# A change to a kernel

A Trainium2 kernel in raw Bass. Each change is traced through the code before it is run; then its result is given, and at the end why.

## The inputs

From the reference program:

~~~python
kernel_name = 'mk_gnn_resnorm_d2_gnn_r8_989f23'
~~~

The reference program's inputs, by name, type and shape:

~~~text
x: float32 [12500, 64]
src: int32 [400000]
dst: int32 [400000]
edge_attr_64: float32 [400000, 64]
L0_gnn_W1_l: float32 [64, 64]
L0_gnn_b1_l: float32 [64]
L0_gnn_W1_r: float32 [64, 64]
L0_gnn_W2_l: float32 [64, 64]
L0_gnn_b2_l: float32 [64]
L0_gnn_W2_r: float32 [64, 64]
L1_gnn_Wq: float32 [64, 64]
L1_gnn_bq: float32 [64]
L1_gnn_Wk: float32 [64, 64]
L1_gnn_bk: float32 [64]
L1_gnn_We: float32 [64, 64]
L1_gnn_be: float32 [64]
L1_gnn_Wv: float32 [64, 64]
L1_gnn_bv: float32 [64]
~~~

## The kernel

This version passes the check below. Parts that the changes do not touch are left out, as marked.

~~~python
from contextlib import ExitStack
import numpy as np
import concourse.bass as bass
from concourse import mybir
F32 = mybir.dt.float32
BF16 = mybir.dt.bfloat16
F16 = mybir.dt.float16
I32 = mybir.dt.int32
ALU = mybir.AluOpType
ACT = mybir.ActivationFunctionType
AX = mybir.AxisListType.X
ENG = mybir.EngineType
P = 128
D = 64
HEADS = 4
HD = D // HEADS
K = 5
SLOTS = 5
SPLIT = 3
ROW = SPLIT * D
PAIRS = -(-K // 2)
CH = 7
SUBS = 5
# ... lines 24 to 30 stand in the diff
EPS = 1e-5
def program(nc, x, edges, dst, W1l, b1, W1r, W2l, b2, W2r, Wq, bq, Wk, bk, We, be, Wv, bv, edge_attr, out):
    N = x.shape[0]
    E = dst.shape[0]
    NB = -(-N // P)
    FULL = N // P
    REST = N - FULL * P
    GE = P * K
    G = E // GE
    TURNS = G // SLOTS
    BIG = TURNS // SUBS
    RING = SUBS * SLOTS
# ... lines 43 to 45 left out
    GC = TURNS
    GS = G - GC
    SUM_RING = SUBS * SUM_SLOTS
    ROWS = SUBS * W
    HALF = NB // 2
# ... lines 51 to 54 left out
    h_rows = nc.dram_tensor("h_rows", (NB * P, D), F32, kind="Internal").ap()
# ... lines 56 to 59 left out
    with ExitStack() as ctx:
# ... lines 61 to 64 left out
        def sem(name):
            return ctx.enter_context(nc.semaphore(name))
# ... lines 67 to 69 left out
        node_q = sb("node_q", [P, NB, ROW], BF16)
        degree = sb("degree", [P, NB], F32)
        src_ids = sb("src_ids", [P, RING, K], I32)
# ... lines 73 to 78 stand in the diff
        attr = sums_space[:, 0:at].rearrange("p (i f) -> p i f", i=EE_A)
        edge_space = sb("edge_space", [P, max(tiles_b, SLOTS) * K * D], F32)
        ee_out = (sums_space[:, at:at + tiles_a * K * D].rearrange("p (i f) -> p i f", i=tiles_a),
                  edge_space[:, 0:tiles_b * K * D].rearrange("p (i f) -> p i f", i=tiles_b))
        at += tiles_a * K * D
        counts = sums_space[:, at:at + NB * ROWS].rearrange("p (b r) -> p b r", b=NB)
        many = sums_space[:, at:at + NB * W]
        many16 = sums_space[:, at + NB * W:at + 3 * NB * W // 2].bitcast(F16)
        assert at + NB * ROWS <= NB * ROW // 2
        ee_in = edge_space[:, 0:SLOTS * K * D].rearrange("p (u k f) -> p u k f", u=SLOTS, k=K)
        hot = sb("hot", [P, SLOTS, K, P], BF16)
# ... lines 90 to 95 left out
        clipped = sb("clipped", [P, K * HEADS], F32)
        message = sb("message", [P, SLOTS, K, D], F32)
# ... lines 98 to 109 stand in the diff
            assert spare_at[0] <= SLOTS * K * D
            part = late[:, spare_at[0] - count:spare_at[0]]
            return part if dt == F32 else part.bitcast(dt)
        place, pair, offset, beyond = (spare(SUBS * K) for _ in range(4))
        place_i, block_i, ring_src = (spare(SUBS * K, I32) for _ in range(3))
# ... lines 115 to 117 left out
        rows = spare(D + 1)
        at = EE_A * 2 * PAIRS * D + tiles_a * K * D + NB * ROWS
# ... lines 120 to 123 left out
        at = SLOTS * K * P
# ... lines 125 to 165 left out
        at = 3 * (G + 1)
        irow = later[:, at:at + 4 * G].bitcast(I32).rearrange("p (m g) -> p m g", m=4)
        at += 4 * G
        before = later[:, at:at + G + 1].bitcast(I32)
# ... lines 170 to 172 left out
        before_s = later[:, at:at + GS + 1].bitcast(I32)
# ... lines 174 to 179 left out
        assert at + 2 * GC <= NB * 2 * D
        table = sb("table", [1, G + 8], I32)
        tables = attention_space[0:1].bitcast(I32)
        sum_table, counted_table = tables[:, 0:GS + 8], tables[:, GS + 8:GS + 8 + GC]
        assert GS + 8 + GC <= K * P // 2 + K * D
        ps_sum = psum("ps_sum", [P, 512])
        ps_t = psum("ps_t", [P, 1024])
        ps_e = psum("ps_e", [P, 512])
        ps_hot32 = psum("ps_hot32", [P, 512])
        ps_hot = ps_hot32[:].bitcast(BF16)
# ... lines 190 to 196 stand in the diff
        ps_counts = (ps_kv[:, 0:HALF * W], ps_kv[:, 512:512 + HALF * W])
        ps_windows = (ps_kv[:, 0:SUBS * (D + 1)].rearrange("p (s f) -> p s f", s=SUBS),
# ... lines 199 to 201 left out
        assert W * NB >= P
# ... lines 203 to 205 left out
        assert CH * P <= 896
        HALVES = ((0, 4), (4, CH))
        kvq_parts = [(0, 2, ps_kv[:, 0:512]), (2, 2, ps_kv[:, 512:1024]), (4, 2, ps_e[:]), (6, 1, ps_hot32[:])]
        assert sum(count for _, count, _ in kvq_parts) == CH
# ... lines 210 to 219 left out
        def two_use(kind, c, half):
            at = two_order.index((kind, c, half))
            first, end = HALVES[half]
# ... lines 223 to 242 left out
        def hold(engine):
            engine.nop(nofuse=True)
        class Pass:
            def __init__(self, name):
                self.got = [sem(f"{name}_got{u}") for u in range(SLOTS)]
# ... lines 248 to 253 stand in the diff
                    self.rows, self.row_hot, self.row_summed = (sem(f"{name}_{n}") for n in ("rows", "row_hot", "row_summed"))
                    self.o_got, self.o_hot, self.o_summed, self.o_added, self.o_step = (
# ... lines 256 to 262 stand in the diff
                    self.query = sem("att_query")
                    self.scored = sem("att_scored")
# ... lines 265 to 267 left out
        class Stage:
            def __init__(self, name, layer=False, table=False, norm=False):
# ... lines 270 to 274 left out
                if norm:
                    self.totalled, self.spread = sem(f"{name}_totalled"), sem(f"{name}_spread")
# ... lines 277 to 280 left out
        class Extra:
            def __init__(self):
                self.hot, self.hot_t, self.hot_c = sem("x_hot"), sem("x_hot_t"), sem("x_hot_c")
                self.query = sem("x_query")
                self.hot32, self.summed, self.added = sem("x_hot32"), sem("x_summed"), sem("x_added")
        sum_x, sum_h, att, extra = Pass("sx"), Pass("sh"), Pass("att"), Extra()
# ... lines 287 to 292 left out
        h_rows_v = h_rows.rearrange("(b p) f -> p b f", p=P)
# ... lines 294 to 297 left out
        def counted_words(engine, turn, n):
            _, words = nc.values_load_multi_w_load_instructions(
                counted_table[0:1, bass.ds(turn, n)],
# ... lines 301 to 320 stand in the diff
                b, 0, NB - 1, skip_runtime_bounds_check_because="blocks come from destinations below N, by the table")
        def over_features(a):
            return a.rearrange("p (i o) -> p i o", o=1).to_broadcast([P, CH, D])
        @block.sync
        def _(sp):
            first_sources = PARTS[0][1] * SUM_SLOTS
            sp.dma_start(src_ids[:, 0:first_sources, :], edges_v[:, GC:GC + first_sources, 0:K]).then_inc(ids_in, 16)
            dst_v = dst.rearrange("(q r e) -> q r e", q=TURNS, r=SLOTS)
            for first, end in ((0, WIDE), (WIDE, TURNS)):
                sp.dma_start(dst_all[first:end], dst_v[first:end]).then_inc(dst_landed, 16)
            for i, w in enumerate((W1l, W1r, W2l, W2r, Wk, Wv, Wq, We, We)):
                sp.dma_start(w_in[:, i, :], w).then_inc(w_landed, 16)
            for i, b in enumerate((bk, bv, bq)):
                sp.dma_start(wkvq[D:D + 1, i * D:(i + 1) * D], b.rearrange("(o d) -> o d", o=1)).then_inc(w_landed, 16)
            sp.dma_start(be_row[:, 0, :], be.rearrange("(o d) -> o d", o=1)).then_inc(w_landed, 16)
            for i, b in enumerate((b1, b2)):
                sp.dma_start(bias[:, i, :], b.rearrange("(o d) -> o d", o=1).to_broadcast([P, D])).then_inc(w_landed, 16)
            sp.wait_ge(be_ready, 1)
            sp.dma_start(be_dram.rearrange("s d -> (s d)").rearrange("(o f) -> o f", o=1), be_split[:].rearrange("o s d -> o (s d)")).then_inc(be_stored, 16)
            def store_rows(d, view, tile, parts):
                with sp.Fori(0, CHUNKS) as c:
                    sp.wait_ge(d.ready, c * parts + parts)
                    sp.dma_start(view[:, bass.ds(c * CH, CH), :], tile[:, bass.ds(c * CH, CH), :]).then_inc(d.stored, 16)
            def load_sources(part, ring, landed, slots, first_group):
                sp.wait_ge(ids_in, 16 * landed)
                first, end = PARTS[part]
                sp.dma_start(src_ids[:, first * slots:end * slots, :],
                             edges_v[:, bass.ds(ring * (SUBS * slots) + (first_group + first * slots), (end - first) * slots), 0:K]).then_inc(ids_in, 16)
            def load_destinations(first, count):
                sp.dma_start(dst_ids[:, bass.ds(first * K, count * K)].rearrange("p (g k) -> p g k", g=count),
                             edges_v[:, bass.ds(first, count), K:2 * K]).then_inc(dst_in, 16)
            def load_edges(ring, rings):
                load_destinations(ring * SUM_RING + GC, rings * SUM_RING)
                load_destinations(ring * SUBS, rings * SUBS)
                sp.dma_start(counted_src[:, bass.ds(ring * (SUBS * K), rings * SUBS * K)].rearrange("p (g k) -> p g k", g=rings * SUBS),
                             edges_v[:, bass.ds(ring * SUBS, rings * SUBS), 0:K]).then_inc(dst_in, 16)
            def load_attr(e, per):
                sp.dma_start(attr[:, 0:per, 0:K * D], attr_v[:, bass.ds(e, per), :]).then_inc(attr_in, 16)
            def feed_sums(p, phase, first_e, per):
                def refill(j, T, ring, rings, following, sources):
                    if following:
                        e = first_e + (T * SUBS + j + 1) * per
                        sp.wait_ge(ee_turned, e)
# ... lines 364 to 370 stand in the diff
                    sp.wait_ge(ee_turned, first_e)
                load_attr(first_e, per)
                with sp.Fori(0, BIG - 2) as T:
                    if not phase:
                        sp.wait_ge(dst_in, T * (16 * 3) + 16 * 3)
# ... lines 376 to 378 left out
                if not phase:
                    sp.wait_ge(dst_in, 16 * 3 * (BIG - 1))
                    sp.dma_start(dst_ids[:, G * K:].rearrange("p (g k) -> p g k", g=AHEAD), edges_v[:, 0:AHEAD, K:2 * K]).then_inc(dst_in, 16)
# ... lines 382 to 387 left out
            def feed_attention(p):
                sp.wait_ge(ee_stored, 16 * 2 * BIG * len(PARTS))
                def products(t):
                    for part, (first, end) in enumerate(PARTS):
                        sp.wait_ge(p.message, t * SLOTS + end)
                        sp.dma_start(ee_in[:, first:end].rearrange("p u k f -> p u (k f)"),
                                     ee_v[:, bass.ds(t * SLOTS + first, end - first), :]).then_inc(p.ee[part], 16)
# ... lines 395 to 403 left out
            sp.wait_ge(be_stored, 16)
            for i in range(2 * PAIRS):
                sp.dma_start(be_parts[0:SPLIT, i, :], be_dram).then_inc(be_landed, 16)
# ... lines 407 to 413 left out
            with sp.Fori(0, CHUNKS - 1) as c:
                sp.wait_ge(d_end.normed, c + 1)
                sp.dma_start(out_full[:, bass.ds(c * CH, CH), :], node_x[:, bass.ds(c * CH, CH), D:2 * D]).then_inc(d_end.stored, 16)
            sp.wait_ge(d_end.normed, CHUNKS)
            sp.dma_start(out_full[:, (CHUNKS - 1) * CH:FULL, :], node_x[:, (CHUNKS - 1) * CH:FULL, D:2 * D]).then_inc(d_end.stored, 16)
            sp.dma_start(out[FULL * P:N, :], node_x[0:REST, FULL, D:2 * D]).then_inc(d_end.stored, 16)
            sp.wait_ge(d_end.stored, 16 * (CHUNKS + 1))
        @block.gpsimd
        def _(pool):
# ... lines 423 to 434 left out
            def gather(p, through, phase, table_rows, into, width):
                def row_gather(into_slot, ids, got):
                    nc.gpsimd.indirect_dma_start(
                        out=into_slot, out_offset=None, in_=table_rows, in_offset=bass.IndirectOffsetOnAxis(ap=ids, axis=0),
                    ).then_inc(got, 16)
                def beyond_windows(T, j):
                    skipped, _, _, some = counted_words(ENG.Pool, T * SUBS + j, 1)[0]
                    with pool.If(some):
                        pool.wait_ge(p.number, T * NUMBERS + NUMBERS)
# ... lines 444 to 450 stand in the diff
                            if j == first:
# ... lines 452 to 458 stand in the diff
                                if first_slots_free and at == min(beyond_at):
# ... lines 460 to 466 stand in the diff
                elif phase:
                    with pool.Fori(0, BIG) as T:
                        ring(T, False, SUM_SLOTS)
                else:
                    ring(0, True, SUM_SLOTS)
                    with pool.Fori(1, BIG) as T:
                        ring(T, False, SUM_SLOTS)
# ... lines 474 to 477 left out
            def split_queries(c):
                raw, rest = raw_queries[:, c % 2], raw_queries[:, 2]
                into = node_q[:, c * CH:(c + 1) * CH, :]
                pool.wait_ge(d_kvq.read, c + 1)
                nc.gpsimd.tensor_copy(into[:, :, 0:D], raw).then_inc(split_step, 1)
                pool.wait_ge(split_step, 3 * c + 1)
                nc.gpsimd.tensor_tensor(rest, raw, into[:, :, 0:D], ALU.subtract).then_inc(split_step, 1)
                pool.wait_ge(split_step, 3 * c + 2)
                nc.gpsimd.tensor_copy(into[:, :, D:2 * D], rest).then_inc(split_step, 1)
# ... lines 487 to 495 stand in the diff
                    split_queries(c - 1)
            split_queries(CHUNKS - 1)
            pool.wait_ge(d_kvq.stored, 16 * CHUNKS)
            gather(att, att.message, 2, kv_rows, kv, 2 * D)
# ... lines 500 to 502 left out
        def _(pe):
# ... lines 504 to 510 left out
            last.then_inc(wT, 1)
            pe.wait_ge(w_ready, 1)
            pe.wait_ge(windows_ready, 1)
# ... lines 514 to 520 stand in the diff
                pe.wait_ge(attr_in, landed)
                pe.wait_ge(ee_copied, e + 1)
                for pair in range(PAIRS):
                    tp = nc.tensor.transpose(ps_t[:, pair * P:(pair + 1) * P], attr[:, i, pair * P:(pair + 1) * P], ident[:])
                tp.then_inc(ee_turned, 1)
            def edge_products(e):
                pe.wait_ge(ee_copied, e + 2)
                nc.tensor.matmul(ps_e[:, 0:PAIRS * P], ones16[:], be_parts[:].rearrange("p i d -> p (i d)"), start=True, stop=False)
                for pair in range(PAIRS):
                    mm = nc.tensor.matmul(ps_e[:, pair * P:(pair + 1) * P], attrT[:, pair, :], we2[:],
                                          start=False, stop=(pair == PAIRS - 1))
                mm.then_inc(ee_made, 1)
            def sum_pairs(p, phase, first_e, per, nodes, width, rows_there, there):
                assert per < SUM_SLOTS
                def count_tile(T, s, k):
                    i = T * (SUBS * K) + (s * K + k)
                    if k == 0:
                        pe.wait_ge(p.copied, T * SUBS + s + 1)
                    pe.wait_ge(p.pair_hot, i + 1)
                    for half, bank in enumerate(ps_counts):
                        mm = nc.tensor.matmul(bank, place_hot[:, k, :], pair_hot[:, k, half * HALF * W:(half + 1) * HALF * W],
                                              start=(k == 0), stop=(k == K - 1))
                    mm.then_inc(p.counted, 1)
                def count_rows(T, first, end):
                    if first == 0:
                        pe.wait_ge(p.copied, T * SUBS + SUBS + 1)
                        pe.wait_ge(rows_there, there)
                    for b in range(first, end):
                        mm = nc.tensor.matmul(ps_rows[:, 0:width], counts[:, b, :], nodes[:, b, D:D + width],
# ... lines 550 to 556 stand in the diff
                            mm = nc.tensor.matmul(to[:, s, 0:width], one_hots[0:ROWS, s, :], rows[0:ROWS, 0:width], start=True, stop=True)
                    mm.then_inc(p.row_summed, 1)
                def sum_beyond(T, s):
                    skipped, _, _, some = counted_words(ENG.PE, T * SUBS + s, 1)[0]
                    with pe.If(some):
                        pe.wait_ge(p.o_got, skipped * (16 * K) + 16 * K)
                        hold(pe)
                        with pe.Fori(0, NB) as b:
                            n = skipped * NB + b
# ... lines 566 to 591 stand in the diff
                                sum_beyond(T, beyond_at[at])
                            if at in blocks_at:
                                count_rows(T, *blocks_at[at])
                            e = first_e + t * per + u
                            if 0 < u <= per:
# ... lines 597 to 603 stand in the diff
                tp.then_inc(done, 1)
            def layer_one(d):
                def turn(c):
                    pe.wait_ge(d.meant, c + 1)
                    for half, (first, end, bank) in enumerate(one_banks[c % 2]):
                        if c >= 2:
                            pe.wait_ge(d.copied, 2 * (c - 2) + half + 1)
                        turn_blocks(node_x, c, first, end, bank, d.turned)
                def multiply(c):
                    to = one_products[c % 2]
# ... lines 614 to 616 left out
                    for i in range(CH):
                        mm = nc.tensor.matmul(to[:, i * D:(i + 1) * D], turned_rows[c % 2][:, i, :], w1[:], start=True, stop=True)
                    mm.then_inc(d.product, 1)
# ... lines 620 to 624 left out
            def layer_two(d, kvq):
                def turn(kind, c):
# ... lines 627 to 630 left out
                    for half, (first, end) in enumerate(HALVES):
                        at, bank = two_use(kind, c, half)
# ... lines 633 to 638 left out
                def multiply(c):
                    pe.wait_ge(d.copied, two_use("rows", c, 1)[0] + 1)
                    if c > 0:
                        pe.wait_ge(d.read, c)
                    for i in range(CH):
                        mm = nc.tensor.matmul(ps_q[:, i * D:(i + 1) * D], stageT[:, i, :], w2[:], start=True, stop=True)
                    mm.then_inc(d.product, 1)
                def keys_values_queries(c):
# ... lines 647 to 651 left out
                    for first, count, to in kvq_parts:
                        for i in range(count):
                            mm = nc.tensor.matmul(to[:, i * 3 * D:(i + 1) * 3 * D], stage[0:D + 1, first + i, :], wkvq[:],
                                                  start=True, stop=True)
                    mm.then_inc(kvq.product, 1)
# ... lines 657 to 673 left out
            def query_rows(to, turned, block_rows):
                for k in range(K):
                    for s in range(SPLIT):
                        mm = nc.tensor.matmul(to[:, k * D:(k + 1) * D], turned[:, k, :], block_rows[:, s * D:(s + 1) * D],
# ... lines 678 to 684 left out
            def sum_messages(to, one_hots, messages, done):
                for k in range(K):
                    mm = nc.tensor.matmul(to, one_hots[:, k, :], messages[:, k, :], start=(k == 0), stop=(k == K - 1))
                mm.then_inc(done, 1)
            def extra_queries(p, x, word, u):
                before, first, more = word
# ... lines 691 to 700 left out
            def extra_sums(x, word, u):
                before, first, more = word
# ... lines 703 to 706 left out
            def attend(p, x):
# ... lines 708 to 710 left out
                with pe.Fori(0, TURNS) as t:
                    words = group_words(ENG.PE, t, 1, SLOTS + 2)
# ... lines 713 to 732 left out
        def _(act):
# ... lines 734 to 754 left out
            def layer_two(d, kvq):
                def copy_part(kind, c):
                    for half, (first, end) in enumerate(HALVES):
                        at, bank = two_use(kind, c, half)
# ... lines 759 to 831 left out
            def extra_copies(word):
                before, first, more = word
# ... lines 834 to 842 left out
            words = group_words(ENG.Activation, 0, 0, 1)
# ... lines 844 to 847 left out
            with act.Fori(0, TURNS) as t:
                words = group_words(ENG.Activation, t, 0, SLOTS + 1)
# ... lines 850 to 864 left out
        def _(dve):
# ... lines 866 to 874 left out
            v.engine_nop().then_inc(att.scored, 1)
            for s in (ee_copied, ee_made, sum_x.x_added, sum_h.x_added):
                v.engine_nop().then_inc(s, 1)
# ... lines 878 to 885 stand in the diff
                    v.engine_nop().then_inc(one, 1)
            for _ in range(SLOTS - 1):
                v.engine_nop().then_inc(att.message, 1)
            v.memset(node_x[:, FULL, :], 0.0).then_inc(consts, 1)
# ... lines 890 to 896 stand in the diff
            v.memset(ones16[:], 1.0)
            v.memset(zeros16[:], 0.0)
            v.memset(be_parts[:], 0.0)
            st.link(v.memset(table[:], 0))
# ... lines 901 to 910 left out
            v.tensor_tensor(span[:, 1, :], span[:, 1, :], span[:, 4, :], ALU.bitwise_or).then_inc(span_ready, 1)
# ... lines 912 to 926 left out
            v.engine_nop().then_inc(w_ready, 1)
# ... lines 928 to 934 left out
            v.memset(sum_table, 0)
# ... lines 936 to 938 left out
            st.link(v.tensor_single_scalar(crow_i[:, 0, :], irow[:, 2, 0:GC], P - 1, ALU.bitwise_and))
            v.tensor_copy(window_row[:, 1, :], crow_i[:, 0, :])
            v.tensor_copy(window_row[:, 0, :], irow[:, 2, 0:GC]).then_inc(windows_ready, 1)
# ... lines 942 to 949 stand in the diff
            v.tensor_scalar(crow[:, 3, 0:GC], crow[:, 2, 0:GC], 1.0, float(NB - 1), ALU.add, ALU.min)
            st.link(v.tensor_tensor_scan(crow[:, 1, 1:GC + 1], srow[:, 0, 0:GC], crow[:, 0, 0:GC], 0.0, ALU.mult, ALU.add))
            st.link(v.scalar_tensor_tensor(crow[:, 4, 0:GC], crow[:, 1, 0:GC], float(1 << 15), crow[:, 0, 0:GC], ALU.mult, ALU.add))
            st.link(v.scalar_tensor_tensor(crow[:, 5, 0:GC], crow[:, 3, 0:GC], float(1 << 8), crow[:, 4, 0:GC], ALU.mult, ALU.add))
            st.link(v.scalar_tensor_tensor(crow[:, 6, 0:GC], crow[:, 2, 0:GC], 2.0, crow[:, 5, 0:GC], ALU.mult, ALU.add))
            v.tensor_copy(counted_table[:, 0:GC], crow[:, 6, 0:GC])
            st.link(v.tensor_copy(srow[:, 1, 0:G], irow[:, 0, :]))
            st.link(v.tensor_tensor_scan(srow[:, 2, 1:G + 1], srow[:, 0, 0:G], srow[:, 1, 0:G], 0.0, ALU.mult, ALU.add))
            st.link(v.tensor_copy(before, srow[:, 2, :]))
            v.tensor_copy(table[:, G + 1:G + 2], before[:, G:G + 1])
            v.tensor_tensor(table[:, 1:G + 1], before[:, 0:G], irow[:, 1, :], ALU.bitwise_or)
            dve.wait_ge(windows_spread, 1)
            v.tensor_copy(window, ps_e[:, 0:2 * GC].rearrange("p (m g) -> p m g", m=2)).then_inc(table_ready, 1)
# ... lines 963 to 967 left out
            def add_rows(b, sums, nodes, count_edges):
                if count_edges:
                    v.tensor_tensor(degree[:, bass.ds(b, 1)], degree[:, bass.ds(b, 1)], sums[:, D:D + 1], ALU.add)
                return v.tensor_tensor(nodes[:, bass.ds(b, 1), 0:D], nodes[:, bass.ds(b, 1), 0:D],
                                       sums[:, 0:D].rearrange("p (o f) -> p o f", o=1), ALU.add)
            def sum_one_hots(g, b, into, ready):
                v.scalar_tensor_tensor(into, dst_ids[:, bass.ds((g + GC) * K, K)].rearrange("p (k o) -> p k o", o=1).to_broadcast([P, K, P]),
                                       base[:, bass.ds(b, 1)], sum_columns.rearrange("p (o n) -> p o n", o=1).to_broadcast([P, K, P]),
                                       ALU.subtract, ALU.is_equal).then_inc(ready, 1)
# ... lines 977 to 997 left out
            def beyond_window(p, T, s, nodes, count_edges):
                skipped, _, _, some = counted_words(ENG.DVE, T * SUBS + s, 1)[0]
                with dve.If(some):
                    v.tensor_scalar(outside[:, 0, :], pair[:, s * K:(s + 1) * K], 4096.0, -1e6, ALU.is_lt, ALU.mult).then_inc(p.o_step, 1)
                    dve.wait_ge(p.o_step, skipped * 2 + 1)
                    v.tensor_tensor(outside[:, 1, :], outside[:, 0, :], dst_ids[:, bass.ds(T * (SUBS * K) + s * K, K)], ALU.add).then_inc(p.o_step, 1)
                    dve.wait_ge(p.o_step, skipped * 2 + 2)
                    hold(dve)
                    with dve.Fori(0, NB) as b:
                        n = skipped * NB + b
                        v.scalar_tensor_tensor(sum_hot_x, outside[:, 1, :].rearrange("p (k o) -> p k o", o=1).to_broadcast([P, K, P]),
                                               base[:, bass.ds(b, 1)], sum_columns.rearrange("p (o n) -> p o n", o=1).to_broadcast([P, K, P]),
                                               ALU.subtract, ALU.is_equal).then_inc(p.o_hot, 1)
                        dve.wait_ge(p.o_summed, n + 1)
                        add_rows(b, ps_further, nodes, count_edges).then_inc(p.o_added, 1)
                        dve.wait_ge(p.o_added, n + 2)
# ... lines 1014 to 1060 stand in the diff
                        hold(dve)
                        v.tensor_copy(node_h[:, bass.ds(T * ZEROED, ZEROED), 0:D], zero[:].rearrange("p (b f) -> p b f", b=1).to_broadcast([P, ZEROED, D]))
                        sum_ring(p, T, nodes, count_edges)
                    v.memset(node_h[:, (BIG - 1) * ZEROED:NB, 0:D], 0.0)
                    dve.wait_ge(dst_in, 16 * 3 * (BIG - 1) + 16)
                    sum_ring(p, BIG - 1, nodes, count_edges)
# ... lines 1067 to 1072 stand in the diff
            def centre(c, d):
                z = node_x[:, c * CH:(c + 1) * CH, D:2 * D]
                v.tensor_reduce(total[:, c % 2], z, AX, ALU.add).then_inc(d.totalled, 1)
                dve.wait_ge(d.totalled, c + 1)
                v.scalar_tensor_tensor(z, over_features(total[:, c % 2]), -1.0 / D, z, ALU.mult, ALU.add).then_inc(d.centred, 1)
            def variance(c, d, squared):
                of = var[:, c * CH:(c + 1) * CH]
                dve.wait_ge(d.squared, c + 1)
                v.tensor_reduce(of, squared, AX, ALU.add).then_inc(d.spread, 1)
                dve.wait_ge(d.spread, c + 1)
                v.tensor_scalar(of, of, 1.0 / D, EPS, ALU.mult, ALU.add).then_inc(d.var, 1)
            def inverse_root(c, d):
                dve.wait_ge(d.std, c + 1)
                of = std[:, c * CH:(c + 1) * CH]
                v.reciprocal(of, of).then_inc(d.rooted, 1)
            def products_in(bank):
# ... lines 1089 to 1096 stand in the diff
            for c in range(CHUNKS):
                mean(c, d_one, node_x)
# ... lines 1099 to 1102 left out
                dve.wait_ge(d_one.read, c + 1)
                v.tensor_scalar_max(h, h, 0.0).then_inc(d_one.ready, 1)
# ... lines 1105 to 1112 stand in the diff
                    dve.wait_ge(split_done, c - 1)
                for i, (first, count, part) in enumerate(kvq_parts):
# ... lines 1115 to 1120 left out
            for c in range(CHUNKS):
                z = node_x[:, c * CH:(c + 1) * CH, D:2 * D]
                dve.wait_ge(d_two.product, c + 1)
                v.tensor_tensor(z, z, products_in(ps_q), ALU.add).then_inc(d_two.read, 1)
# ... lines 1125 to 1152 left out
            def add_sums(b, sums):
                nodes = node_x[:, bass.ds(block_at(b), 1), D:2 * D]
                return v.tensor_tensor(nodes, nodes, sums.rearrange("p (o f) -> p o f", o=1), ALU.add)
            def extra_hots(word, g):
                before, first, more = word
# ... lines 1158 to 1163 left out
            def extra_sums(word, g):
                before, first, more = word
                with dve.If(more):
                    with dve.Fori(0, more) as j:
# ... lines 1168 to 1170 left out
                        dve.wait_ge(x.added, n + 1)
                        dve.wait_ge(x.summed, n + 1)
                        add_sums(b, ps_extra[:, 0:D]).then_inc(x.added, 1)
            words = group_words(ENG.DVE, 0, 0, 2)
# ... lines 1175 to 1177 left out
            with dve.Fori(0, TURNS) as t:
                words = group_words(ENG.DVE, t, 1, SLOTS + 3)
# ... lines 1180 to 1197 left out
            word = group_words(ENG.DVE, TURNS, 1, 1)[0]
# ... lines 1199 to 1204 left out
            word = group_words(ENG.DVE, TURNS, 0, 1)[0]
# ... lines 1206 to 1216 left out
def kernel(**inputs):
    import concourse.bacc as bacc
    from concourse.bass_utils import run_bass_kernel_spmd as run
    E = inputs["src"].shape[0]
# ... lines 1221 to 1228 left out
    for n, a in arrays.items():
        a = np.ascontiguousarray(a)
        feeds[f"in_{n}"] = a
        args.append(nc.dram_tensor(f"in_{n}", a.shape, mybir.dt.from_np(a.dtype), kind="ExternalInput").ap())
    shape = tuple(np.asarray(inputs["x"]).shape)
    args.append(nc.dram_tensor("out_0", shape, F32, kind="ExternalOutput").ap())
# ... lines 1235 to 1237 left out
~~~

## The check

Each version is built for the chip and then run in the instruction-level simulator with its race detector on. The run must end, and the outputs must be finite and agree with the reference within bounds. A version can fail by a data race, a semaphore race, a deadlock, NaN or inf, wrong values, a read of memory that it has not written, or a refusal by the build. The simulator fills memory that was never written with NaN and refuses most reads of bytes that still belong to an earlier tile. The race detector takes semaphore waits and drains, with what follows from them, as order. Queue order serves between TensorE's matmuls and transposes, except in the row-tile case below; on another engine it does not order a compute instruction's write after an earlier compute instruction's read, whatever the distance. It also counts as data races, when nothing orders them, two engines on one PSUM bank and 32-partition quadrant, reads included; two matmuls from different row tiles of one tiling mode into one bank and quadrant; and two Pool instructions in which different Q7 cores both read or both write the same 16 partitions, the cores being counted from each operand's start partition. A wait on an engine's compute instruction covers its earlier compute instructions. Most reads of SBUF or PSUM bytes last written under another tensor's name are refused, padding included.

## Change 1, to the kernel above

~~~diff
--- before.py
+++ after.py
@@ -24,7 +24,8 @@
 EE_A, EE_B = 3, 2
 AHEAD = 2
 SUM_SLOTS = SLOTS - 1
-HOTS = SUM_SLOTS - AHEAD
+BEHIND = 2
+FREE = SLOTS - 1
 W = 10
 NUMBERS = 4
 PARTS = ((0, 3), (3, 5))
@@ -73,6 +74,8 @@
         dst_ids = sb("dst_ids", [P, (G + AHEAD) * K], I32)
         counted_src = sb("counted_src", [P, GC * K], I32)
         kv = sb("kv", [P, SLOTS, K, 2 * D], F32)
+        kv_space = kv[:].rearrange("p u k f -> p (u k f)")
+        sum_rows = kv_space[:, 0:(SLOTS + 1) * K * (D + 1)].rearrange("p (u k f) -> p u k f", u=SLOTS + 1, k=K)
         tiles_a, tiles_b = ((end - first) * EE_A for first, end in PARTS)
         sums_space = node_q[:].rearrange("p b f -> p (b f)").bitcast(F32)
         at = EE_A * 2 * PAIRS * D
@@ -98,12 +101,13 @@
         def as_hots(tile, first):
             return tile[:, first:first + K * P].rearrange("p (k n) -> p k n", k=K)
         early, late = hot[:].rearrange("p u k n -> p (u k n)").bitcast(F32), message[:].rearrange("p u k d -> p (u k d)")
-        sum_hot = (as_hots(early, 0), as_hots(early, K * P))
-        sum_hot_x = as_hots(late, K * P)
-        row_hots = (as_hots(late, 0), sum_hot_x)
+        sum_hot = (as_hots(early, 0), as_hots(early, K * P), as_hots(late, 0), as_hots(late, K * P))
+        sum_hot_x = as_hots(kv_space, (SLOTS + 1) * K * (D + 1))
+        assert (SLOTS + 1) * K * (D + 1) + K * P <= SLOTS * K * 2 * D
         place_hot = early[:, 2 * K * P:].bitcast(BF16).rearrange("p (k n) -> p k n", k=K)
         between = sb("between", [P, K * NB * W // 2], F32)
         pair_hot = between[:].bitcast(BF16).rearrange("p (k n) -> p k n", k=K)
+        row_hots = (as_hots(between, 0), as_hots(between, K * P))
         spare_at = [2 * K * P]
         def spare(count, dt=F32):
             spare_at[0] += count
@@ -190,7 +194,7 @@
         ps_q = psum("ps_q", [P, 512])
         ps_kv = psum("ps_kv", [P, 1024])
         ps_query = (ps_q, ps_kv[:, 512:1024], ps_q, ps_kv[:, 512:1024], ps_e)
-        ps_main = (ps_sum, ps_q)
+        ps_main = [bank[:, half * (D + 1):(half + 1) * (D + 1)] for bank in (ps_sum, ps_q) for half in range(2)]
         ps_extra = ps_kv[:, 0:512]
         ps_further = ps_hot32[:, 0:D + 1]
         ps_rows = ps_kv[0:ROWS, 0:D + 1]
@@ -248,6 +252,7 @@
                 self.hot = sem(f"{name}_hot")
                 self.summed = sem(f"{name}_summed")
                 self.step = sem(f"{name}_step")
+                self.added = sem(f"{name}_added")
                 if name != "att":
                     self.x_hot, self.x_summed, self.x_added = (sem(f"{name}_x_{n}") for n in ("hot", "summed", "added"))
                     self.pair_hot, self.counted, self.copied = (sem(f"{name}_{n}") for n in ("pair_hot", "counted", "copied"))
@@ -256,7 +261,6 @@
                         sem(f"{name}_o_{n}") for n in ("got", "hot", "summed", "added", "step"))
                     self.number = sem(f"{name}_number")
                 else:
-                    self.added = sem("att_added")
                     self.ee = [sem(f"att_ee{i}") for i in range(len(PARTS))]
                     self.hot_t = sem("att_hot_t")
                     self.hot_c = sem("att_hot_c")
@@ -301,20 +305,26 @@
                 engines=[engine], min_val=0, max_val=2**31 - 1,
                 skip_runtime_bounds_check_because="any word is one of the table's, which are not negative")
             return [((w >> 15) & 127, (w >> 8) & 127, (w >> 1) & 127, w & 1) for w in words]
-        def group_words(engine, turn, ahead, n, of=table, slots=SLOTS):
+        def sum_words(engine, turn, ahead, n):
             _, words = nc.values_load_multi_w_load_instructions(
-                of[0:1, bass.ds(turn * slots + (1 - ahead), n)],
+                sum_table[0:1, bass.ds(turn * SUM_SLOTS + (BEHIND + 1 - ahead), n)],
+                engines=[engine], min_val=0, max_val=2**31 - 1,
+                skip_runtime_bounds_check_because="any word is one of the table's, which are not negative")
+            return [(w & 65535, (w >> 16) & 127, w >> 23) for w in words]
+        def group_words(engine, turn, ahead, n):
+            _, words = nc.values_load_multi_w_load_instructions(
+                table[0:1, bass.ds(turn * SLOTS + (1 - ahead), n)],
                 engines=[engine], min_val=0, max_val=2**31 - 1,
                 skip_runtime_bounds_check_because="any word is one of the table's, which are not negative")
             return [(w & 65535, (w >> 16) & 127, w >> 23) for w in words]
         tiles_at = {}
         for s in range(SUBS):
             for k in range(K):
-                tiles_at.setdefault(3 * s + k // 2, []).append((s, k))
-        copied_at = {3 * s + 2: s for s in range(SUBS)}
-        beyond_at = {3 * s + SUM_SLOTS: s for s in range(SUBS)}
-        first_rows = 3 * SUBS
-        spread = SUM_RING - first_rows
+                tiles_at.setdefault(3 * s + (1 if k < 2 else 2), []).append((s, k))
+        copied_at = {3 * s + 4: s for s in range(SUBS)}
+        beyond_at = {3 * s + SLOTS: s for s in range(SUBS)}
+        first_rows = 3 * SUBS + 1
+        spread = SUM_RING - 1 - first_rows
         blocks_at = {first_rows + i: (i * NB // spread, (i + 1) * NB // spread) for i in range(spread)}
         def block_at(b):
             return nc.s_assert_within(
@@ -364,7 +374,7 @@
                         load_attr(e, per)
                     for part, (_, end) in enumerate(PARTS):
                         if j + 1 == end:
-                            sp.wait_ge(p.hot, (T * SUBS + end) * SUM_SLOTS + 2 + HOTS)
+                            sp.wait_ge(p.summed, (T * SUBS + end) * SUM_SLOTS + FREE)
                             if sources:
                                 load_sources(part, ring, 2 * (phase * BIG + rings) + part, SUM_SLOTS, GC)
                 if phase:
@@ -444,7 +454,7 @@
                         pool.wait_ge(p.o_added, skipped * NB + 1)
                         hold(pool)
                         for k in range(K):
-                            row_gather(into[:, SUM_SLOTS, k, 0:width], ring_src[:, j * K + k:j * K + k + 1], p.o_got)
+                            row_gather(into[:, SLOTS, k, 0:width], ring_src[:, j * K + k:j * K + k + 1], p.o_got)
                 def ring(T, first_slots_free, slots):
                     for j in range(SUBS):
                         for part, (first, _) in enumerate(PARTS):
@@ -452,7 +462,7 @@
                                 pool.wait_ge(ids_in, T * (16 * len(PARTS)) + 16 * (phase * BIG * len(PARTS) + part + 1))
                         for u in range(slots):
                             at = j * slots + u
-                            if not (first_slots_free and j == 0):
+                            if not (first_slots_free and at < SLOTS):
                                 pool.wait_ge(through, T * (SUBS * slots) + at + 1)
                                 hold(pool)
                             if phase < 2 and at in beyond_at:
@@ -460,7 +470,7 @@
                                     pool.wait_ge(table_ready, 1)
                                 beyond_windows(T, beyond_at[at])
                             for k in range(K):
-                                row_gather(into[:, u, k, 0:width], src_ids[:, at, k:k + 1], p.got[u])
+                                row_gather(into[:, at % SLOTS, k, 0:width], src_ids[:, at, k:k + 1], p.got[at % SLOTS])
                 if phase == 2:
                     with pool.Fori(0, BIG) as T:
                         ring(T, False, SLOTS)
@@ -487,9 +497,9 @@
                 pool.wait_ge(split_step, 3 * c + 3)
                 nc.gpsimd.tensor_tensor(into[:, :, 2 * D:], rest, into[:, :, D:2 * D], ALU.subtract).then_inc(split_done, 1)
                 pool.wait_ge(split_done, c + 1)
-            gather(sum_x, sum_x.hot, 0, x, kv, D)
+            gather(sum_x, sum_x.summed, 0, x, sum_rows, D)
             pool.wait_ge(d_one.stored, 16 * CHUNKS)
-            gather(sum_h, sum_h.hot, 1, h_rows, kv, D)
+            gather(sum_h, sum_h.summed, 1, h_rows, sum_rows, D)
             for c in range(CHUNKS):
                 scale(c, d_two)
                 if c > 0:
@@ -514,7 +524,7 @@
             nc.tensor.matmul(ps_e[:, 0:2 * GC], srow[:, 0, 0:P], window_row.rearrange("p m g -> p (m g)"), start=True, stop=True).then_inc(windows_spread, 1)
             def sum_group(to, one_hots, u, done):
                 for k in range(K):
-                    mm = nc.tensor.matmul(to[:, 0:D + 1], one_hots[:, k, :], kv[:, u, k, 0:D + 1],
+                    mm = nc.tensor.matmul(to[:, 0:D + 1], one_hots[:, k, :], sum_rows[:, u, k, :],
                                           start=(k == 0), stop=(k == K - 1))
                 mm.then_inc(done, 1)
             def turn_attr(i, e, landed):
@@ -550,7 +560,7 @@
                                               start=(b == 0), stop=(b == NB - 1))
                     if end == NB:
                         mm.then_inc(p.rows, 1)
-                def sum_rows(T):
+                def sum_windows(T):
                     pe.wait_ge(p.row_hot, T + 1)
                     for to, one_hots in zip(ps_windows, row_hots):
                         for s in range(SUBS):
@@ -566,26 +576,26 @@
                             pe.wait_ge(p.o_added, n + 1)
                             pe.wait_ge(p.o_hot, n + 1)
                             hold(pe)
-                            sum_group(ps_further, sum_hot_x, SUM_SLOTS, p.o_summed)
+                            sum_group(ps_further, sum_hot_x, SLOTS, p.o_summed)
                 with pe.Fori(0, BIG) as T:
                     for j in range(SUBS):
                         t = T * SUBS + j
-                        words = group_words(ENG.PE, t, 0, SUM_SLOTS, sum_table, SUM_SLOTS)
+                        words = sum_words(ENG.PE, t, 0, SUM_SLOTS)
                         for u in range(SUM_SLOTS):
                             at = j * SUM_SLOTS + u
                             before, first, more = words[u]
                             g = t * SUM_SLOTS + u
-                            pe.wait_ge(p.got[u], t * (16 * K) + 16 * K)
-                            pe.wait_ge(p.hot, g + 1 + HOTS)
+                            pe.wait_ge(p.got[at % SLOTS], (T * (SUM_RING // SLOTS) + at // SLOTS) * (16 * K) + 16 * K)
+                            pe.wait_ge(p.hot, g + (1 if at % 2 else 2))
                             hold(pe)
-                            sum_group(ps_main[u % 2], sum_hot[u % 2], u, p.summed)
+                            sum_group(ps_main[at % 4], sum_hot[at % 4], at % SLOTS, p.summed)
                             with pe.If(more):
                                 with pe.Fori(0, more) as i:
                                     n = before + i
                                     pe.wait_ge(p.x_added, n + 1)
                                     pe.wait_ge(p.x_hot, n + 1)
                                     hold(pe)
-                                    sum_group(ps_further, sum_hot_x, u, p.x_summed)
+                                    sum_group(ps_further, sum_hot_x, at % SLOTS, p.x_summed)
                             for s, k in tiles_at.get(at, []):
                                 count_tile(T, s, k)
                             if at in beyond_at:
@@ -597,7 +607,7 @@
                                 edge_products(e - 1)
                             if u < per:
                                 turn_attr(u, e, t * 16 + 16 * (phase * TURNS + 1))
-                    sum_rows(T)
+                    sum_windows(T)
             def turn_blocks(nodes, c, first, end, bank, done, columns_of=slice(None)):
                 for i in range(first, end):
                     tp = nc.tensor.transpose(bank[:, (i - first) * P:(i - first + 1) * P], nodes[:, c * CH + i, columns_of], ident[:])
@@ -878,8 +888,8 @@
             v.engine_nop().then_inc(extra.added, 1)
             v.engine_nop().then_inc(extra.query, 1)
             for p in (sum_x, sum_h):
-                for _ in range(HOTS):
-                    v.engine_nop().then_inc(p.hot, 1)
+                for _ in range(FREE):
+                    v.engine_nop().then_inc(p.summed, 1)
                 for _ in range(K):
                     v.engine_nop().then_inc(p.counted, 1)
                 for one in (p.copied, p.rows, p.o_added):
@@ -890,7 +900,7 @@
             v.memset(node_x[:, 0:FULL, 0:D], 0.0)
             v.memset(degree[:], 0.0)
             v.memset(node_x1[:, :, 2 * D:], 1.0)
-            v.memset(kv[:, :, :, D:D + 1], 1.0)
+            v.memset(sum_rows[:, :, :, D:D + 1], 1.0)
             v.memset(zero[:], 0.0)
             v.memset(attr[:, :, K * D:], 0.0)
             v.memset(we2[:], 0.0)
@@ -942,8 +952,8 @@
             st.link(v.tensor_copy(srow_s[:, 1, 0:GS], irow[:, 0, GC:G]))
             st.link(v.tensor_tensor_scan(srow_s[:, 2, 1:GS + 1], srow[:, 0, 0:GS], srow_s[:, 1, 0:GS], 0.0, ALU.mult, ALU.add))
             st.link(v.tensor_copy(before_s, srow_s[:, 2, :]))
-            v.tensor_copy(sum_table[:, GS + 1:GS + 2], before_s[:, GS:GS + 1])
-            v.tensor_tensor(sum_table[:, 1:GS + 1], before_s[:, 0:GS], irow[:, 1, GC:G], ALU.bitwise_or)
+            v.tensor_copy(sum_table[:, GS + BEHIND + 1:GS + BEHIND + 2], before_s[:, GS:GS + 1])
+            v.tensor_tensor(sum_table[:, BEHIND + 1:GS + BEHIND + 1], before_s[:, 0:GS], irow[:, 1, GC:G], ALU.bitwise_or)
             st.link(v.tensor_single_scalar(crow_i[:, 1, :], irow[:, 2, 0:GC], 7, ALU.arith_shift_right))
             v.tensor_copy(crow[:, 2, 0:GC], crow_i[:, 1, :])
             st.link(v.tensor_copy(crow[:, 0, 0:GC], irow[:, 3, 0:GC]))
@@ -1014,47 +1024,60 @@
                         hold(dve)
             def add_windows(p, T, words, nodes, count_edges):
                 width = D + 1 if count_edges else D
+                dve.wait_ge(p.rows, T + 2)
+                v.tensor_copy(rows[0:ROWS, 0:width], ps_rows[:, 0:width])
                 for i, one_hots in enumerate(row_hots):
                     made = v.scalar_tensor_tensor(one_hots[0:ROWS], row_node[0:ROWS].rearrange("p (k o) -> p k o", o=1).to_broadcast([ROWS, SUBS, P]),
                                                   base[0:ROWS, i:i + 1], sum_columns[0:ROWS].rearrange("p (o n) -> p o n", o=1).to_broadcast([ROWS, SUBS, P]),
                                                   ALU.subtract, ALU.is_equal)
-                dve.wait_ge(p.rows, T + 2)
-                v.tensor_copy(rows[0:ROWS, 0:width], ps_rows[:, 0:width]).then_inc(p.row_hot, 1)
+                made.then_inc(p.row_hot, 1)
                 dve.wait_ge(p.row_summed, T + 1)
                 s = Steps(p.step, T * (2 * SUBS))
                 for sums, which in zip(ps_windows, (2, 1)):
                     for i in range(SUBS):
                         s.link(add_rows(block_at(words[i][which]), sums[:, i, :], nodes, count_edges))
                 hold(dve)
+            def further(p, word, g, nodes, count_edges):
+                before, first, more = word
+                with dve.If(more):
+                    with dve.Fori(0, more) as j:
+                        n = before + j
+                        b = block_at(first + j + 1)
+                        sum_one_hots(nc.s_assert_within(g, 0, GS - 1, skip_runtime_bounds_check_because="the table's first words are 0"),
+                                     b, sum_hot_x, p.x_hot)
+                        dve.wait_ge(p.x_summed, n + 1)
+                        add_rows(b, ps_further, nodes, count_edges).then_inc(p.x_added, 1)
+                        dve.wait_ge(p.x_added, n + 2)
+                        hold(dve)
+            def add_two(p, words, at, n, nodes, count_edges):
+                add_rows(block_at(words[0][1]), ps_main[at % 4], nodes, count_edges).then_inc(p.added, 1)
+                dve.wait_ge(p.added, n)
+                return add_rows(block_at(words[1][1]), ps_main[at % 4 + 1], nodes, count_edges)
             def sum_ring(p, T, nodes, count_edges):
                 ring_numbers(p, T)
                 for j in range(SUBS):
                     t = T * SUBS + j
-                    words = group_words(ENG.DVE, t, 0, SUM_SLOTS + 1, sum_table, SUM_SLOTS)
+                    words = sum_words(ENG.DVE, t, BEHIND + 1, SUM_SLOTS + 2 * BEHIND + 1)
                     for u in range(SUM_SLOTS):
                         at = j * SUM_SLOTS + u
-                        before, first, more = words[u]
                         g = t * SUM_SLOTS + u
-                        sum_one_hots(g + 1, block_at(words[u + 1][1]), sum_hot[(u + 1) % 2], p.hot)
-                        for s, k in tiles_at.get(at, []):
+                        dve.wait_ge(p.summed, g + (FREE + 1 - BEHIND))
+                        hold(dve)
+                        further(p, words[u + 1], g - BEHIND, nodes, count_edges)
+                        if at % 2:
+                            dve.wait_ge(p.hot, g + 1)
+                            add_two(p, words[u:u + 2], at - 3, T * (SUM_RING // 2) + at // 2 + 1, nodes, count_edges)
+                        sum_one_hots(g + BEHIND, block_at(words[u + 2 * BEHIND + 1][1]), sum_hot[(at + BEHIND) % 4], p.hot)
+                        for s, k in tiles_at.get(at + 1, []):
                             pair_hots(p, T, s, k)
-                        dve.wait_ge(p.hot, g + 2 + HOTS)
-                        dve.wait_ge(p.summed, g + 1)
-                        add_rows(block_at(first), ps_main[u % 2], nodes, count_edges)
-                        with dve.If(more):
-                            with dve.Fori(0, more) as j_more:
-                                n = before + j_more
-                                b = block_at(first + j_more + 1)
-                                sum_one_hots(g, b, sum_hot_x, p.x_hot)
-                                dve.wait_ge(p.x_summed, n + 1)
-                                add_rows(b, ps_further, nodes, count_edges).then_inc(p.x_added, 1)
-                                dve.wait_ge(p.x_added, n + 2)
-                                hold(dve)
                         if at in beyond_at:
                             beyond_window(p, T, beyond_at[at], nodes, count_edges)
                 add_windows(p, T, counted_words(ENG.DVE, T * SUBS, SUBS), nodes, count_edges)
             def sum_pairs(p, nodes, count_edges, destinations_follow):
-                sum_one_hots(0, block_at(group_words(ENG.DVE, 0, 0, 1, sum_table, SUM_SLOTS)[0][1]), sum_hot[0], p.hot)
+                for sums in ps_main[2:]:
+                    v.memset(sums, 0.0)
+                for g, word in enumerate(sum_words(ENG.DVE, 0, 0, BEHIND)):
+                    sum_one_hots(g, block_at(word[1]), sum_hot[g], p.hot)
                 if destinations_follow:
                     with dve.Fori(0, BIG - 1) as T:
                         dve.wait_ge(dst_in, T * (16 * 3) + 16 * 3)
@@ -1067,6 +1090,13 @@
                 else:
                     with dve.Fori(0, BIG) as T:
                         sum_ring(p, T, nodes, count_edges)
+                words = sum_words(ENG.DVE, TURNS, BEHIND, BEHIND)
+                for g, word in zip((GS - 2, GS - 1), words):
+                    dve.wait_ge(p.summed, g + FREE + 1)
+                    further(p, word, g, nodes, count_edges)
+                dve.wait_ge(p.hot, GS + BEHIND)
+                add_two(p, words, 2, GS // 2 + 1, nodes, count_edges).then_inc(p.added, 1)
+                dve.wait_ge(p.added, GS // 2 + 2)
             def mean(c, d, nodes):
                 sums = nodes[:, c * CH:(c + 1) * CH, 0:D]
                 v.tensor_tensor(sums, sums, over_features(degree[:, c * CH:(c + 1) * CH]), ALU.mult).then_inc(d.meant, 1)
@@ -1089,8 +1119,6 @@
                 return bank[:, 0:CH * D].rearrange("p (i f) -> p i f", i=CH)
             dve.wait_ge(dst_in, 16 * 3)
             sum_pairs(sum_x, node_x, True, True)
-            v.engine_nop().then_inc(sum_x.hot, 1)
-            dve.wait_ge(sum_x.hot, GS + 2 + HOTS)
             st.link(v.tensor_scalar_max(degree[:], degree[:], 1.0))
             st.link(v.reciprocal(degree[:], degree[:]))
             dve.wait_ge(x_in, 32)
@@ -1105,8 +1133,6 @@
             xs = node_x[:, :, D:2 * D]
             st.link(v.tensor_tensor(xs, xs, bias[:, 1:2, :].to_broadcast([P, NB, D]), ALU.add))
             sum_pairs(sum_h, node_h, False, False)
-            v.engine_nop().then_inc(sum_h.hot, 1)
-            dve.wait_ge(sum_h.hot, GS + 2 + HOTS)
             v.memset(stage[D:D + 1, :, :], 1.0).then_inc(d_kvq.meant, 1)
             def queries(c):
                 if c >= 2:
~~~

### Trace

1. The hunks, in order.
 - Constants: `HOTS` goes; `BEHIND = 2` and `FREE = 4` arrive.
 - `sum_rows`: a six-slot view of `kv`.
 - `sum_hot` gets four buffers, `sum_hot_x` moves into `kv`, and `row_hots` moves into `between`.
 - `ps_main`: four 65-column pieces of `ps_sum` and `ps_q`.
 - `added` is now in every pass. `sum_words` reads a table shifted by two.
 - The `tiles_at`, `copied_at`, `beyond_at` and `first_rows` schedules move.
 - SP and Pool wait on `summed`; gathers use `at % SLOTS`, and beyond-window rows use slot 5.
 - PE: new `got` and `hot` thresholds. DVE: ones column, table offsets, `add_windows`, `further`, `add_two`, a tail, and two old waits removed.

2. Space. `sum_rows` takes 6*5*65 = 1950 floats. `sum_hot_x` ends at 1950+640 = 2590, below 3200. `row_hots` needs 1280 floats in `between`, which has 25*NB. The kept assertion gives 1152+2880+50*NB <= 96*NB, so NB >= 88 and `between` has at least 2200. The two late hots end at 1280, where `spare_at` begins. No overlap there, nor between `sum_rows` and `sum_hot_x`.

3. Who writes `sum_rows`? The gathers write columns 0:64, and `v.memset(sum_rows[:, :, :, D:D + 1], 1.0)` writes column 64 of all six slots. `sum_hot_x` lies after them. Every byte the matmuls read has a writer.

4. Gather reuse. Four increments seed `summed`, and Pool waits for g+1, so groups through g-4 are done. Slot g%5 was last used by g-5. Are that group's further matmuls done too? PE issues them before group g-4, and a wait covers earlier instructions. Groups 0 to 4 go free in the first ring. In phase 1, g=4 waits for 5, after group 0. `got` gives 80 for at=0, 160 for at=5, 320 for at=15, and 400 for the next ring's at=0; each slot is used four times per ring. The counts match.

5. Source ids. `p.summed` at `(T*5+end)*4+4` means all groups of that part were summed, so their gathers had read the ids. Closed.

6. Table words. Group g sits at index g+3. DVE loads nine words from t*4: `words[u]` is g-3, `words[u+1]` is g-2, `words[u+5]` is g+2. The last index is GS+4, inside GS+8. Leading words are zero. The last two hots use dst groups G and G+1, within `G + AHEAD`; the last ring waits for that load. The tail starts at index GS+1, group GS-2. Correct.

7. Banks. At at=1 DVE adds pieces 2 and 3, which `v.memset(sums, 0.0)` zeroed; `hot >= 2` covers that memset. At at=3 it adds groups 0 and 1 from `ps_sum`, after `summed >= 6`. PE may then write `ps_q` for groups 2 and 3. PE group 4 returns to `ps_sum` only at `hot >= 6`, and hot 5 is issued after the at=3 add. For at=5, groups 2 and 3 are read in `ps_q`, and group 6 waits for hot 8, issued after that add. In the next ring at=1 takes 18 and 19. The two accumulation groups in a bank run one after the other, so clearing written bits harms neither: a start clears bits and not data (the Trainium skill, PSUM page). No bank is shared in time.

8. Hot reuse: hot g+2 replaces that of g-2, and `summed >= g+3` shows g-2 finished. Adds: `hot >= g+1` covers the previous second add, and `added` separates the two. Values are 1, 10, then 11 in ring 1; the tail gives GS/2+1 and +2. At the tail, `hot >= GS+2` meets 2+GS increments and also replaces the removed drain of hots.

9. `row_hots` over `pair_hot`: DVE waits for `rows >= T+2` before writing. PE reached that after every count tile. The next `pair_hots` follows the `row_summed` wait. `rows` is copied before the increment on the last one-hot. Ordered both ways.

10. Count schedule. PE uses s=0 tiles at slots 1 and 2; DVE makes them in iterations 0 and 1. Tile k=0 of s=1 is made in iteration 3; its old reader ran at PE slot 1, which needs hot 2. PE slot 4 waits for `copied` of s=0, now listed under `copied_at` key 4, and slot 16 has the same relation to key 16. The code that uses `copied_at` is left out. If it copied after that slot's edge work it would stall, and if before, it would run; no printed line decides.

11. Does the delay of `further` meet `beyond_window`? PE slot 5 does group 5, its further loop, then `sum_beyond`. DVE iteration 5 serves only group 3's further blocks, then enters `beyond_window(0)` and waits for `o_summed`. Groups 4 and 5 are served in iterations 6 and 7. If `some` is nonzero for s=0 and group 4 or 5 has `more`, PE waits for `x_hot` while DVE waits for `o_summed`: a cycle. It needs both. Counted groups are the first GC and the window is ten destinations wide, so `some` is the exceptional path; the drawn data are not shown. With `some` zero the cycle is absent.

12. `further` without `beyond`: PE stalls after group g-2; DVE in iteration g needs only that group's `summed`, then issues `x_hot`. Its add follows `x_summed`, which orders it behind the previous second add through PE. No cycle.

13. Operands: `ps_main` is fp32 PSUM with one PSUM tensor input per DVE add, and Pool touches no PSUM. Nine loaded words and an integer `g` in `s_assert_within` rest on builder behaviour not shown.

14. Weighing: the most dangerous new access is the DVE read of `ps_main` beside PE, closed by `hot >= g+2` on even groups. The conditional cycle of step 11 is the leading failure, then the unseen copy position of step 10. The printed lines force neither. The forecast is a pass, with a deadlock as the alternative.

Verdict before the run: it passes the check (chance of passing: 62 in 100).

### Result

The version deadlocked.

~~~text
DeadlockException: Deadlock detected!
simulate(): machine quiescent with 8 timeline(s) still parked — deadlock:
  Core 0: PE waits for DVE, DVE waits for PE.
  The program has branches, so an instruction said to be still to come may never run.
  Core 0: PE is stuck at I-4540 (EventSemaphore, just before kernel.py:527): sx_x_hot (Sem134) is 11 and must be >= 12. DVE I-8934 (TensorScalarPtr, kernel.py:984) adds 1 on each pass of its loop, and DVE is stuck in that loop at I-11391; 41 more instructions would add to it.
  Core 0: DVE is stuck at I-11391 (TensorCopy, kernel.py:1028): sx_rows (Sem140) is 6 and must be >= 7. PE I-4582 (Matmult, kernel.py:559) adds 1 on each pass of its loop, and PE is stuck in that loop at I-4540.
  Core 0: SP is stuck at I-17846 (FusedRegOps, just before kernel.py:368): ee_turned (Sem120) is 89 and must be >= 90. PE I-3186 (Matmult, kernel.py:534) adds 1 on each pass of its loop, and PE is stuck in that loop at I-4540; 24 more instructions would add to it.
  Core 0: ACT is stuck at I-7758 (EventSemaphore, just before kernel.py:807): ee_made (Sem122) is 89 and must be >= 90. PE I-3243 (Matmult, kernel.py:540) adds 1 on each pass of its loop, and PE is stuck in that loop at I-4540; 24 more instructions would add to it.
  Core 0: PL is stuck at I-1240 (EventSemaphore, just before kernel.py:447): sx_summed (Sem131) is 123 and must be >= 124. PE I-3146 (Matmult, kernel.py:527) adds 1 on each pass of its loo
~~~

## Trying a fix

PE waits for `sx_x_hot` >= 12, DVE in `add_windows` for `sx_rows` >= 7, so T is 5. Pool's line gives `sx_summed` 123: four seeds and groups 0 to 118. Group 118 is slot 18 of ring 5 and has `more`. The new call `further(p, words[u + 1], g - BEHIND, ...)` ends a ring at slot 17, yet PE completes `rows` only after slot 18's further loop, and `sum_windows` after slot 19's. Step 12 missed this ring end. The other lines follow; Pool's is cut. With PE's order kept, a repair must serve slots 18 and 19 before `add_windows`; delaying that instead would collide with the next ring's numbers and pair hots. Step 11's conditional cycle is the same slip: `beyond_window` must follow `further` of its own slot.

~~~diff
--- before.py
+++ after.py
@@ -1064,5 +1064,8 @@
                         dve.wait_ge(p.summed, g + (FREE + 1 - BEHIND))
                         hold(dve)
-                        further(p, words[u + 1], g - BEHIND, nodes, count_edges)
+                        if at >= BEHIND:
+                            further(p, words[u + 1], g - BEHIND, nodes, count_edges)
+                        if at - BEHIND in beyond_at:
+                            beyond_window(p, T, beyond_at[at - BEHIND], nodes, count_edges)
                         if at % 2:
                             dve.wait_ge(p.hot, g + 1)
@@ -1071,6 +1074,9 @@
                         for s, k in tiles_at.get(at + 1, []):
                             pair_hots(p, T, s, k)
-                        if at in beyond_at:
-                            beyond_window(p, T, beyond_at[at], nodes, count_edges)
+                for u in range(SUM_SLOTS - BEHIND, SUM_SLOTS):
+                    g = t * SUM_SLOTS + u
+                    dve.wait_ge(p.summed, g + FREE + 1)
+                    hold(dve)
+                    further(p, words[u + BEHIND + 1], g, nodes, count_edges)
                 add_windows(p, T, counted_words(ENG.DVE, T * SUBS, SUBS), nodes, count_edges)
             def sum_pairs(p, nodes, count_edges, destinations_follow):
@@ -1092,7 +1098,5 @@
                         sum_ring(p, T, nodes, count_edges)
                 words = sum_words(ENG.DVE, TURNS, BEHIND, BEHIND)
-                for g, word in zip((GS - 2, GS - 1), words):
-                    dve.wait_ge(p.summed, g + FREE + 1)
-                    further(p, word, g, nodes, count_edges)
+                dve.wait_ge(p.summed, GS + FREE)
                 dve.wait_ge(p.hot, GS + BEHIND)
                 add_two(p, words, 2, GS // 2 + 1, nodes, count_edges).then_inc(p.added, 1)
~~~

Slots 18 and 19 are served from `words[5]` and `words[6]` before DVE waits for `rows`, and iterations 0 and 1 and the tail no longer repeat them. Windows with keys 5 to 17 move to iterations 7 to 19, after their slots' further blocks, matching PE's order. The needed hots are already issued by then. Longer-lived words in registers, left-out lines of the window code, and a race or value fault hidden in later rings or the second pass remain risks. Chance of passing: 77 in 100.

The patched version passed the check.

The run confirms that PE and DVE now get past the ring's end in both passes and that the values agree; the patched version was not run on a chip. The patch cures the fault. It gives up an overlap: DVE now waits for slot 19's sum before it copies `rows`. The words "before `add_windows`" above are stricter than the code needs for slot 19, whose further blocks need only be served before the wait for `row_summed`. No run tested the moved `beyond_window` alone. "next ring's numbers" guesses at `ring_numbers`, which is left out.

## Why change 1 failed

The deciding rule comes from the code and the message: two waits must not each need an increment that stands behind the other. Before the change DVE served a group's `more` blocks in that group's own iteration, so nothing was unserved when it reached `add_windows`. A chip would hang too; the Trainium skill's page on debugging hangs lists unsatisfiable semaphore waits as a cause.

The trace in hindsight. Step 12 went wrong. It rested on "DVE in iteration g needs only that group's `summed`, then issues `x_hot`." That assumed iteration g always follows iteration g-1 directly. Between `at` 19 and the next ring's `at` 0 stands `add_windows`, with waits on `rows` and `row_summed`.

Tracing slots 18 and 19 by hand through the order of PE's loop for `more`, `count_rows` and `sum_windows` would have shown the cycle.

Step 9 looked only at overwriting in `add_windows`, not at whether its wait can be met. Step 14 then put the wrong cycle first.

Step 11's cycle is sound by the code, but it is not the one reported. The patched version removes it as well: at `at` 7 DVE serves group 5, and only then enters the window whose key is 5.

To carry over. When a change makes one engine serve another's data-dependent requests some iterations late, trace the requests still unserved at each of the serving engine's other waits, at a ring's end and within it, and check that the awaited increment does not stand behind one of them.
